# A change to a kernel

A Trainium2 kernel in raw Bass. Each change is traced through the code before it is run; then its result is given, and at the end why.

## The inputs

From the reference program:

~~~python
kernel_name = 'mk_gnn_preln_d2_gnn_r8_0a64fb'
~~~

The reference program's inputs, by name, type and shape:

~~~text
x: float32 [12500, 32]
src: int32 [212500]
dst: int32 [212500]
edge_attr_32: float32 [212500, 32]
edge_attr_4: float32 [212500, 4]
L0_gnn_weight: float32 [32, 32]
L0_gnn_bias: float32 [32]
L1_gnn_W1: float32 [32, 64]
L1_gnn_b1: float32 [64]
L1_gnn_W2: float32 [64, 256]
L1_gnn_b2: float32 [256]
L1_gnn_si_w0: float32 [8, 8]
L1_gnn_si_w1: float32 [8, 8]
~~~

## The kernel

This version passes the check below. Parts that the changes do not touch are left out, as marked.

~~~python
from contextlib import ExitStack
import numpy as np
import concourse.bass as bass
from concourse import mybir
ALU = mybir.AluOpType
ACT = mybir.ActivationFunctionType
F32 = mybir.dt.float32
BF16 = mybir.dt.bfloat16
I32 = mybir.dt.int32
AX = mybir.AxisListType.X
P = 128
N_NODES, N_EDGES = 12500, 212500
FEAT, HID, MUL = 32, 64, 8
BR = 4
BLOCK = P * BR
BLOCKS = -(-N_NODES // BLOCK)
NR = BLOCKS * BR
NODES = P * NR
BR_LOG, BLOCK_LOG = BR.bit_length() - 1, BLOCK.bit_length() - 1
TILES = 8
CHUNK = TILES * P
RING = 4
CHUNKS = -(-N_EDGES // (CHUNK * RING)) * RING
ITERS = CHUNKS // RING
WIN = 68
ACC_W = NODES + WIN
EARLY = 28
EARLY_ITERS = EARLY // RING
A_ITERS = EARLY // 2
A_UNITS = A_ITERS * (RING + 2)
REG_ITERS = ITERS - EARLY_ITERS
UNITS = ((0, 0), (0, 1), (1, 0), (0, 2), (0, 3), (1, 1))
LOOK = 1
N_PARAMS = 8 + RING
EPS = 1e-5
ALPHA, C110, SI_SCALE = 0.25, 1.0 / np.sqrt(3.0), 1.0 / np.sqrt(float(MUL))
HB = 16
QUAD = 4
QUADS = HB // QUAD
HBATCH = CHUNKS * TILES // HB
TABLE_PARTS = 5
PART_BLOCKS = BLOCKS // TABLE_PARTS
EARLY_LINKS = 6
MID_LINKS = 24
MW = 56
GROUP = 16
GROUP_LOG = GROUP.bit_length() - 1
GROUPS = -(-NODES // (P * GROUP))
MADE = TILES - 1
M_ALL = RING * (REG_ITERS - A_ITERS)
def gnn_program(nc, x_rows, src_all, src_chunks, src_rows, dst_all, dst_chunks, edge_t, sh_chunks,
# ... lines 52 to 55 left out
    with ExitStack() as ctx:
        def sb(name, shape, dt=F32):
            return ctx.enter_context(nc.sbuf_tensor(name, shape, dt))
        def sem(name):
            return ctx.enter_context(nc.semaphore(name))
        table1 = nc.dram_tensor("table1", [NODES, FEAT], F32).ap()
        table2 = nc.dram_tensor("table2", [NODES, FEAT], F32).ap()
        bounds = nc.dram_tensor("bounds", [2, CHUNKS], F32).ap()
        ps = ctx.enter_context(nc.psum_tensor("ps", [P, 8, 512], F32))
        W_BANK, R_BANK, H_BANK, S_BANK = 0, 2, 4, 6
        acc_a = sb("acc_a", [P, ACC_W])
        acc_b = sb("acc_b", [P, ACC_W])
        x = sb("x", [P, NR, FEAT])
        xc = sb("xc", [P, NR, FEAT])
        hn = sb("hn", [P, NR, FEAT])
        stat = sb("stat", [P, 4, NR])
# ... lines 72 to 76 left out
        iota_all = sb("iota_all", [P, P])
        part = sb("part", [P, 1])
# ... lines 79 to 81 left out
        onehot = sb("onehot", [P, 2, TILES, WIN])
# ... lines 83 to 85 left out
        hid = sb("hid", [P, 2, 512])
        q = sb("q", [P, 2, 2, 6, 4, MUL])
        vsh = sb("vsh", [P, TILES, MUL, 3])
        prod_a = sb("prod_a", [P, 2, TILES, 128])
        prod_b = sb("prod_b", [P, 2, 4, 4, MUL, MUL])
        msg_b = sb("msg_b", [P, 2, TILES, MW])
        ident = sb("ident", [P, P])
        split_s = sb("split_s", [P, 2, GROUPS, GROUP * FEAT], BF16)
        low = sb("low", [P, CHUNKS])
        first = sb("first", [P, GROUPS])
        w_l0_s = sb("w_l0_s", [FEAT + 1, FEAT + 1])
        b_l0_s = sb("b_l0_s", [P, FEAT])
        w1_s = sb("w1_s", [P, HID])
        b1_s = sb("b1_s", [HID, 1])
        w2_s = sb("w2_s", [P, 4 * MUL * MUL])
        sel_a_s = sb("sel_a_s", [P, FEAT])
        sel_b_s = sb("sel_b_s", [96, FEAT])
        hist = acc_b[:, :].bitcast(BF16)
        T_ALL = CHUNKS * TILES
        o = 0
        dig_p = msg_b[:, :, :, :].rearrange("p b t k -> p (b t k)").bitcast(BF16)[:, 0:T_ALL]
        dig_r, o = hist[:, o:o + T_ALL], o + T_ALL
        oh_p, o = hist[:, o:o + 2 * P * HB].rearrange("p (b q j t) -> p b q j t", b=2, q=QUADS, t=QUAD), o + 2 * P * HB
        oh_r, o = hist[:, o:o + 2 * NR * HB].rearrange("p (b q j t) -> p b q j t", b=2, q=QUADS, t=QUAD), o + 2 * NR * HB
# ... lines 110 to 121 left out
        early_digit = flat_b[:, 0:CHUNK].bitcast(I32)
        early_sel = flat_b[:, CHUNK:CHUNK + TILES * NR].rearrange("p (t r) -> p t r", r=NR)
        early_p = hid[:, :, :].rearrange("p b e -> p (b e)")
        early_r_all = msg_b[:, :, :, :].rearrange("p b t k -> p (b t k)")
        early_r = early_r_all[:, 0:TILES * NR].rearrange("p (t r) -> p t r", r=NR)
# ... lines 127 to 141 left out
        assert after_split + 2 * CHUNKS <= NR * FEAT
        low_i = acc_a[:, 5 * T_ALL:5 * T_ALL + CHUNKS].bitcast(I32)
        flat_q = q[:, :, :, :, :, :].rearrange("p b h g t i -> p (b h g t i)")
        early_g = flat_q[:, 0:TILES * (FEAT + 1)].rearrange("p (t f) -> p t f", f=FEAT + 1)
        later_w = 2 * CHUNKS
        later = early_r_all[0:1, 0:2 * later_w].rearrange("a (b c) -> a b c", b=2)
        early_norm = flat_q[:, TILES * (FEAT + 1):TILES * (FEAT + 2)]
        early_mean = flat_q[:, TILES * (FEAT + 2):TILES * (FEAT + 3)]
        early_x = flat_q[:, TILES * (FEAT + 3):TILES * (2 * FEAT + 3)].rearrange("p (t f) -> p t f", f=FEAT)
        src_loaded, dst_loaded, dstc_loaded, x_loaded, par_loaded = (
            sem(n) for n in ("src_loaded", "dst_loaded", "dstc_loaded", "x_loaded", "par_loaded"))
        bounds_done, bounds_out, bounds_in = sem("bounds_done"), sem("bounds_out"), sem("bounds_in")
        iota_done = sem("iota_done")
        hist_ready, hist_used, degrees_done = sem("hist_ready"), sem("hist_used"), sem("degrees_done")
        dve_chain = sem("dve_chain")
# ... lines 157 to 175 left out
        hidden_psum, hidden_ready = sem("hidden_psum"), sem("hidden_ready")
# ... lines 177 to 190 left out
        def by_block(dram):
            return dram.rearrange("(b p r) f -> p b r f", p=P, r=BR)
        def blocks_of(tile):
            return tile[:, :, :].rearrange("p (b r) f -> p b r f", r=BR)
        def wait(eng, s, value):
            if not isinstance(value, int) or value > 0:
                eng.wait_ge(s, value)
        def over_iterations(eng, body):
            body(0)
            with eng.Fori(1, ITERS - 1) as i:
                body(i)
            body(ITERS - 1)
        def final_blocks(eng, c):
            return eng.value_load(row_i[0:1, 2, bass.ds(c, 1)], min_val=0, max_val=BLOCKS - 1)
        def next_block(eng, done, final, finish):
            with eng.If(final > eng.snap(done, min_val=0, max_val=BLOCKS)):
                finish(eng.snap(done, min_val=0, max_val=BLOCKS - 1))
                eng.reg_add(done, done, 1)
        def other_blocks(eng, done, finish):
            with eng.Fori(eng.snap(done, min_val=0, max_val=BLOCKS - 1), BLOCKS) as b:
                finish(nc.s_assert_within(b, min_val=0, max_val=BLOCKS - 1))
        def counter(eng, name):
            reg = eng.alloc_register(name)
            eng.reg_mov(reg, 0)
            return reg
        def ef_of(j):
            return ef[64 * (j % 2):64 * (j % 2) + 64, 512 * (j // 2):512 * (j // 2) + 512]
        def by_column(staged):
            return staged.rearrange("f (p r) -> f r p", r=BR)
        def block_rows(dram, b):
            return by_block(dram)[:, bass.ds(b, 1), :, :].rearrange("p b r f -> p (b r) f")
        def block_columns(tile, b):
            return tile[:, bass.ds(b * BR, BR), :]
# ... lines 224 to 229 left out
        GATH = 16 * TILES
        def taken(alone):
            return TILES - 1 if alone else TILES
        def landed1(i, alone):
            first_table = GATH * EARLY_ITERS
            if alone:
                return 16 * taken(True) * i + (first_table + GATH * A_ITERS - 16 * taken(True) * (A_ITERS - 1))
            return GATH * i + (first_table + GATH)
        def landed2(i):
            return GATH * i + (landed1(REG_ITERS - 1, True) + GATH)
        def number(i, j):
            return RING * i + (j - RING * A_ITERS)
# ... lines 242 to 245 left out
        def _(sp):
# ... lines 247 to 251 left out
            sp.dma_start(dst_c, dst_chunks.rearrange("(q s) e -> q s e", s=2)).then_inc(dstc_loaded, 16)
            sp.dma_start(dst_i, dst_all).then_inc(dst_loaded, 16)
            sp.dma_start(w_l0_s[:, :], w_l0).then_inc(par_loaded, 16)
            sp.dma_start(b_l0_s[:, :], b_l0.to_broadcast([P, FEAT])).then_inc(par_loaded, 16)
            for j in range(RING):
                sp.dma_start(w1_s[32 * j:32 * j + 32, :], w1).then_inc(par_loaded, 16)
            sp.dma_start(b1_s[:, :], b1).then_inc(par_loaded, 16)
            sp.wait_ge(params_clear, 1)
            sp.dma_start(w2_s[0:HID + 1, :], w2).then_inc(par_loaded, 16)
            sp.dma_start(sel_a_s[:, :], sel_a).then_inc(par_loaded, 16)
            sp.dma_start(sel_b_s[0:64, :], sel_b).then_inc(par_loaded, 16)
            sp.dma_start(sel_b_s[64:96, :], skip_w).then_inc(par_loaded, 16)
            sp.dma_start(ident[:, :], ident_in).then_inc(par_loaded, 16)
            def load0(i):
                for j in range(RING):
                    sp.wait_ge(gathered[j], GATH * (i + 1))
                    sp.dma_start(idx[:, j, :], load_from(src_chunks, RING * i + RING + j)).then_inc(idx_in[j], 16)
            def load_key(c, j):
                row = src_rows[c:c + 1, MADE * P:] if isinstance(c, int) else src_rows[bass.ds(c, 1), MADE * P:]
                sp.dma_start(keys[:, j, :], row.to_broadcast([P, P])).then_inc(keys_in[j], 16)
            def load1(i, alone):
                for j in range(RING):
                    sp.wait_ge(gathered[j], landed1(i, alone))
                    sp.dma_start(idx[:, j, :], load_from(src_chunks, RING * i + (EARLY + RING + j))).then_inc(idx_in[j], 16)
                    if alone:
                        sp.wait_ge(key_ready, number(i, j) + 1)
                        load_key(RING * i + (EARLY + RING + j), j)
            def load_from(dram, c):
                return dram[c] if isinstance(c, int) else dram[bass.ds(c, 1)].rearrange("a p k -> (a p) k")
            with sp.Fori(0, EARLY_ITERS - 1) as i:
                load0(i)
            sp.dma_start(early_src, src_rows[0:1, :].to_broadcast([P, CHUNK])).then_inc(early_src_in, 16)
            load0(EARLY_ITERS - 1)
            sp.wait_ge(bounds_done, 2)
# ... lines 286 to 304 left out
            for j in range(RING):
                sp.wait_ge(gathered[j], landed1(REG_ITERS - 1, True))
                sp.dma_start(idx[:, j, :], src_chunks[j]).then_inc(idx_in[j], 16)
                sp.dma_start(sh[:, j, :, :], sh_chunks[j].rearrange("p (t d) -> p t d", d=4)).then_inc(sh_in[j], 16)
# ... lines 309 to 313 left out
            def store(b):
                sp.wait_ge(out_ready, b + 1)
                sp.dma_start(block_rows(out, b), block_columns(xc, b)).then_inc(out_stored, 16)
# ... lines 317 to 337 left out
            def gather(i, table, iteration, free, tiles=TILES):
                for j in range(RING):
                    pool.wait_ge(idx_in[j], 16 * (iteration + 1))
                    free(RING * i + j, j)
                    pool.sem_inc(slots_opened, 1)
                    for t in range(tiles):
                        pool.indirect_dma_start(
                            out=g[:, j, t, 0:FEAT], out_offset=None, in_=table,
                            in_offset=bass.IndirectOffsetOnAxis(ap=idx[:, j, t:t + 1], axis=0),
                        ).then_inc(gathered[j], 16)
            def kept_four_before(c, j):
                wait(pool, kept, c - RING + 1)
            def used_in(first_unit, per_iteration, position):
                def free(i):
                    return lambda c, j: pool.wait_ge(
                        onehot1_ready, first_unit + per_iteration * i + position[j] + 3)
                return free
# ... lines 355 to 370 left out
        def _(act):
            def square_root(n):
                act.wait_ge(root_asked, n)
                act.activation(root[:, :], stat[:, 1, :], ACT.Sqrt).then_inc(root_given, 1)
            def keep(i):
                for j in range(RING):
                    act.wait_ge(gathered[j], GATH * (i + 1))
                    dest = early[:, bass.ds((RING * i + j) * (TILES * FEAT), TILES * FEAT)]
                    act.activation(dest.rearrange("p (t f) -> p t f", f=FEAT), g[:, j, :, 0:FEAT],
                                   ACT.Copy).then_inc(kept, 1)
# ... lines 381 to 389 left out
            def next_sources(e):
                act.wait_ge(early_digits, e + 1)
                row = src_rows[e + 1:e + 2, :] if isinstance(e, int) else src_rows[bass.ds(e + 1, 1), :]
                act.dma_start(early_src, row.to_broadcast([P, CHUNK])).then_inc(early_src_in, 16)
            with act.Fori(0, EARLY - 1) as e:
                next_sources(e)
            def mid_block(b):
                for k in range(2):
                    act.wait_ge(root_asked, 2 * b + (3 + k))
                    act.activation(root[:, 0:BR], stat[:, 1, 0:BR], ACT.Sqrt).then_inc(root_given, 1)
                act.wait_ge(mid_go, b + 1)
                act.activation(acc_a[0:FEAT + 1, bass.ds(b * BLOCK, BLOCK)],
                               zero[0:FEAT + 1, :].to_broadcast([FEAT + 1, BLOCK]), ACT.Copy).then_inc(acc_a_clear, 1)
                act.wait_ge(table2_ready, b + 1)
                act.dma_start(block_rows(table2, b), block_columns(hn, b)).then_inc(table2_out, 16)
# ... lines 405 to 409 left out
            act.activation(hid[HID:P, :, :].rearrange("p b e -> p (b e)"),
                           zero[HID:P, :].to_broadcast([P - HID, 1024]), ACT.Copy).then_inc(acc_b_clear, 1)
            act.wait_ge(acc_b_clear, 2)
            act.activation(hid[HID:HID + 1, :, :].rearrange("p b e -> p (b e)"),
                           one[HID:HID + 1, :].to_broadcast([1, 1024]), ACT.Copy).then_inc(acc_b_clear, 1)
            blocks1 = counter(act, "act_blocks1")
            with act.Fori(A_ITERS, REG_ITERS) as i:
                next_block(act, blocks1, final_blocks(act, RING * i + (EARLY + LOOK)), mid_block)
            other_blocks(act, blocks1, mid_block)
            act.activation(acc_a[0:FEAT + 1, NODES:ACC_W],
                           zero[0:FEAT + 1, :].to_broadcast([FEAT + 1, WIN]), ACT.Copy).then_inc(acc_a_clear, 1)
            act.wait_ge(acc_b_clear, 3)
            for n in range(-(-NR // 4)):
# ... lines 423 to 426 left out
                act.activation(dest, ps[0:32, S_BANK + n % 2, 0:128 * k].rearrange("f (r p) -> f r p", p=P),
                               ACT.Copy).then_inc(turned_used, 1)
            def relu(i, j, h):
                if isinstance(i, int) and i >= ITERS:
                    return
                act.wait_ge(hidden_psum, 2 * (RING * i + j) + h + 1)
                act.activation(hid[0:HID, h, :], ps[0:HID, H_BANK + h, :], ACT.Relu,
                               bias=b1_s[:, 0:1]).then_inc(hidden_ready, 1)
            def coefs(i, j):
                if isinstance(i, int) and i >= ITERS:
                    return
                c = RING * i + j
                act.wait_ge(gathered[j], landed2(i))
                act.wait_ge(sh_in[j], 16 * (i + 1))
                wait(act, weights_used, 2 * c - 2)
                for t in range(TILES):
                    act.activation(q[:, j % 2, t // 4, 1:5, t % 4, :],
                                   g[:, j, t, 0:FEAT].rearrange("p (g i) -> p g i", i=MUL), ACT.Copy,
                                   scale=sh[:, j, t, 0:1])
                act.activation(q[:, j % 2, :, 5, :, :],
                               g[:, j, :, 0:MUL].rearrange("p (h t) i -> p h t i", h=2), ACT.Copy).then_inc(coefs_ready, 1)
            def after(i, j, n):
                return i + (j + n) // RING, (j + n) % RING
# ... lines 450 to 453 left out
            def steps(i):
                for j in range(RING):
                    relu(*after(i, j, 1), 1)
                    coefs(*after(i, j, 1))
                    relu(*after(i, j, 2), 0)
            over_iterations(act, steps)
        @block.tensor
        def _(pe):
# ... lines 462 to 465 left out
            def count(i):
                for b in range(2):
                    pe.wait_ge(hist_ready, 2 * i + b + 1)
                    for t in range(HB):
                        mm = pe.matmul(deg, oh_p[:, b, t // QUAD, :, t % QUAD],
                                       oh_r[:, b, t // QUAD, :, t % QUAD], start=False, stop=False,
                                       skip_group_check=True)
                    mm.then_inc(hist_used, 1)
            with pe.Fori(0, HBATCH // 2) as i:
                count(i)
            pe.matmul(deg, zero_b, zero_b[:, 0:NR], start=False, stop=True,
                      skip_group_check=True).then_inc(degrees_done, 1)
            def segment_sums(oh, lhs, j, b, done, layer):
                groups = [(lhs[0], 0, 0)] if layer == 0 else [(lhs[0], 0, 0), (lhs[1], 128, 1)]
                for rows, col, _ in groups:
                    for t in range(TILES):
                        r = rows(t)
                        m = r.shape[1]
                        mm = pe.matmul(ps[0:m, S_BANK + b, col:col + WIN], r, oh(t),
                                       start=(t == 0), stop=(t == TILES - 1))
                mm.then_inc(done, 1)
            def window_sums(c, lhs, j, b, done, layer):
                span = pe.value_load(row_i[0:1, 1, bass.ds(c, 1)], min_val=0, max_val=NODES)
                with pe.Fori(0, span + 1, WIN):
                    pe.reg_add(windows[layer], windows[layer], 1)
                    pe.wait_ge(opened[layer], pe.snap(windows[layer]))
                    segment_sums(lambda t: onehot[:, b, t, :], lhs, j, b, done, layer)
            def take(n, c, j, b, rows):
                pe.wait_ge(onehot1_ready, n + 1)
                wait(pe, added1, n - 1)
                window_sums(c, [rows], j, b, seg1_done, 0)
            def early_norms(e):
                pe.wait_ge(early_p_ready, e + 1)
                for t in range(TILES):
                    mm = pe.matmul(ps[:, W_BANK + t // 4, NR * (t % 4):NR * (t % 4 + 1)],
                                   early_p[:, P * t:P * (t + 1)], norm_src[:, :], start=True, stop=True)
                mm.then_inc(early_norm_psum, 1)
            def source_rows(m, b):
                if isinstance(m, int) and m >= M_ALL:
                    return
                pe.wait_ge(source_ready, m + 1)
                wait(pe, row_made, m - 1)
                for k in range(GROUPS):
                    for n in range(3):
                        mm = pe.matmul(ps[:, R_BANK + b, :], source[:, b, k, :], split[n][:, k, :],
                                       start=(k == 0 and n == 0), stop=(k == GROUPS - 1 and n == 2))
                mm.then_inc(rows_psum, 1)
            def beside_early(i):
                for pos, (is_early, k) in enumerate(UNITS):
                    n = len(UNITS) * i + pos
                    if is_early:
                        pe.wait_ge(early_g_ready, 2 * i + k + 1)
                        take(n, 2 * i + k, 0, pos % 2, lambda t: early_g[:, t, :])
                    else:
                        if UNITS[(pos + 1) % len(UNITS)][0]:
                            early_norms(2 * i + UNITS[pos + 1][1])
                        pe.wait_ge(gathered[k], landed1(i, False))
                        take(n, RING * i + (EARLY + k), k, pos % 2, lambda t: g[:, k, t, :])
            def alone(i):
                for j in range(RING):
                    source_rows(number(i, j) + 1, (j + 1) % 2)
                    pe.wait_ge(gathered[j], landed1(i, True))
                    pe.wait_ge(row_made, number(i, j) + 1)
                    take(RING * i + (A_UNITS - RING * A_ITERS + j), RING * i + (EARLY + j), j, j % 2,
                         lambda t: g[:, j, t, :])
                    if j == LOOK:
                        next_block(pe, blocks1, final_blocks(pe, RING * i + (EARLY + LOOK)), mid_block)
            blocks1 = counter(pe, "pe_blocks1")
            def mid_block(b):
                pe.wait_ge(mid_go, b + 1)
                for r in range(BR):
                    mm = pe.matmul(mid_ps[:, r, :], by_column(staged1)[:, r, :],
                                   w_l0_s[:, :], start=True, stop=True)
                mm.then_inc(mid_ready, 1)
            pe.wait_ge(acc_a_clear, 1)
            beside_early(0)
            with pe.Fori(1, A_ITERS) as i:
                beside_early(i)
            pe.wait_ge(par_loaded, 16 * N_PARAMS)
            pe.wait_ge(split_ready, 1)
            source_rows(0, 0)
# ... lines 547 to 551 left out
            for n in range(-(-NR // 4)):
                wait(pe, turned_used, n - 1)
                for r in range(4 * n, min(NR, 4 * n + 4)):
                    k = (r - 4 * n) * P
                    mm = pe.transpose(ps[0:32, S_BANK + n % 2, k:k + P], hn[:, r, :], ident[:, :])
                mm.then_inc(turned, 1)
            def half(i, j, ahead):
                j, h = j + ahead // 2, ahead % 2
                return i + j // RING, j % RING, h
            def beyond(i, j, h):
                return isinstance(i, int) and i >= ITERS
            def hidden(i, j):
                if beyond(i, j, 0):
                    return
                k = 2 * (RING * i + j)
                pe.wait_ge(ef_in[j], 16 * (i + 1))
                wait(pe, hidden_ready, k)
                for at in (0, 256):
                    for h in range(2):
                        row = 64 * (j % 2) + 32 * h
                        mm = pe.matmul(ps[0:HID, H_BANK + h, at:at + 256], w1_s[row:row + 32, :],
                                       ef[row:row + 32, 512 * (j // 2) + at:512 * (j // 2) + at + 256], start=True,
                                       stop=True, tile_position=(row, 0))
                mm.then_inc(hidden_psum, 2)
            def weights(i, j, h):
                if beyond(i, j, h):
                    return
                k = 2 * (RING * i + j) + h
                pe.wait_ge(hidden_ready, k + 1)
                wait(pe, weights_used, k - 1)
                for t in range(4):
                    mm = pe.matmul(w_ps[h][:, t, :], hid[:, h, P * t:P * t + P], w2_s[:, :], start=True, stop=True)
                mm.then_inc(weights_ready, 1)
            def messages_of(b):
                return [lambda t: prod_a[:, b, t, :], lambda t: msg_b[:, b, t, :]]
            def layer2(i):
                for j in range(RING):
                    c = RING * i + j
                    b = j % 2
                    weights(*half(i, j, 2))
                    weights(*half(i, j, 3))
                    hidden(i + (j + 2) // RING, (j + 2) % RING)
                    pe.wait_ge(messages_ready, c + 1)
                    wait(pe, added2, c - 1)
                    window_sums(c, messages_of(b), j, b, seg2_done, 1)
                    if j == LOOK:
                        next_block(pe, blocks2, final_blocks(pe, RING * i + (LOOK - 1)), out_block)
# ... lines 599 to 605 left out
            def out_block(b):
                pe.wait_ge(fin_go, b + 1)
                for r in range(BR):
                    pe.matmul(fin_ps[:, r, :], by_column(staged2[0])[:, r, :], sel_a_s[:, :],
                              start=True, stop=False)
                    mm = pe.matmul(fin_ps[:, r, :], by_column(staged2[1])[:, r, :], sel_b_s[:, :],
                                   start=False, stop=True)
                mm.then_inc(fin_ready, 1)
            over_iterations(pe, layer2)
            other_blocks(pe, blocks2, out_block)
        @block.vector
        def _(dve):
# ... lines 618 to 625 left out
            def link(ins):
                chain[0] += 1
                ins.then_inc(dve_chain, 1)
                dve.wait_ge(dve_chain, chain[0])
            def rows(ap, n):
                return ap[:, :, None].to_broadcast([P, NR, n])
# ... lines 632 to 645 left out
            def centre(x, xc, hn, link=link, number=None):
                n = x.shape[1]
                total, v = stat[:, 0, 0:n], stat[:, 1, 0:n]
                link(dve.tensor_reduce(total, x, AX, ALU.add))
                link(dve.tensor_scalar(v, total, -1.0 / FEAT, None, ALU.mult))
                link(dve.tensor_tensor(xc, x, v[:, :, None].to_broadcast([P, n, FEAT]), ALU.add))
                link(dve.tensor_tensor(hn, xc, xc, ALU.mult))
                link(dve.tensor_reduce(total, hn, AX, ALU.add))
                link(dve.tensor_scalar(v, total, 1.0 / FEAT, EPS, ALU.mult, ALU.add))
                rsqrt(v, stat[:, 2, 0:n], link, number)
# ... lines 656 to 668 left out
                                   ALU.logical_shift_left))
            link(dve.scalar_tensor_tensor(out=src_r, in0=src_i, scalar=BR - 1, in1=src_b,
                                          op0=ALU.bitwise_and, op1=ALU.bitwise_or))
            link(dve.tensor_scalar(low_i, src_i.rearrange("p (c t) -> p c t", t=TILES)[:, :, MADE],
                                   GROUP - 1, None, ALU.bitwise_and))
            link(dve.tensor_copy(low[:, :], low_i))
            for k in range(GROUPS):
                link(dve.tensor_scalar(first[:, k:k + 1], part[:, :], float(P * k), None, ALU.add))
            link(dve.tensor_copy(dig_p, src_p))
            link(dve.tensor_copy(dig_r, src_r))
            def count(i):
                for b in range(2):
                    n = 2 * i + b
                    wait(dve, hist_used, n - 1)
                    for iota, dig, oh, m in ((iota_p, dig_p, oh_p, P), (iota_r, dig_r, oh_r, NR)):
                        for k in range(QUADS):
                            ins = dve.tensor_tensor(
                                oh[:, b, k, :, :], iota,
                                dig[:, None, bass.ds(n * HB + k * QUAD, QUAD)].to_broadcast([P, m, QUAD]),
                                ALU.is_equal)
                    ins.then_inc(hist_ready, 1)
# ... lines 690 to 696 left out
            for k in range(TABLE_PARTS):
                part_r = slice(k * PART_BLOCKS * BR, (k + 1) * PART_BLOCKS * BR)
                dve.scalar_tensor_tensor(
                    out=hn[:, part_r, :], in0=xc[:, part_r, :], scalar=0.0,
                    in1=norm_src[:, part_r, None].to_broadcast([P, PART_BLOCKS * BR, FEAT]),
                    op0=ALU.max, op1=ALU.mult).then_inc(table1_ready, 1)
            dve.memset(whole[:, GROUPS - 1, :], 0.0).then_inc(whole_clear, 1)
            dve.wait_ge(dstc_loaded, 16)
            dve.tensor_reduce(mm_c[:, 0, :], dst_c, AX, ALU.min).then_inc(bounds_done, 1)
            dve.tensor_reduce(mm_c[:, 1, :], dst_c, AX, ALU.max).then_inc(bounds_done, 1)
            dve.wait_ge(dst_loaded, 16)
            link(dve.tensor_copy(dst_rel[:, :], dst_i))
# ... lines 709 to 720 left out
                link(dve.tensor_tensor(later[:, 1 - k, 0:CHUNKS], later[:, k, 0:CHUNKS],
                                       later[:, k, shift:shift + CHUNKS], ALU.min))
                shift, k = 2 * shift, 1 - k
            link(dve.tensor_copy(row_i[:, 2, :], later[:, k, 0:CHUNKS]))
            link(dve.tensor_scalar(row_i[:, 2, :], row_i[:, 2, :], BLOCK_LOG, None, ALU.logical_shift_right))
            dve.sem_inc(rows_ready, 1)
            def make_onehot(c, b, done):
                dve.tensor_tensor(onehot[:, b, :, :], iota_all[:, None, 0:WIN].to_broadcast([P, TILES, WIN]),
                                  dst_rel[:, bass.ds(c * TILES, TILES)][:, :, None].to_broadcast([P, TILES, WIN]),
                                  ALU.is_equal).then_inc(done, 1)
            def add_sums(at, b, layer, done):
                if layer == 0:
                    parts = [(acc_a, FEAT + 1, 0)]
                else:
                    parts = [(acc_a, P, 0), (acc_b, MW, 128)]
                for acc, m, col in parts:
                    here = acc[0:m, bass.ds(at, WIN)]
                    ins = dve.tensor_tensor(here, here, ps[0:m, S_BANK + b, col:col + WIN], ALU.add)
                ins.then_inc(done, 1)
            def bounds_of(c):
                return (dve.value_load(row_i[0:1, 0, bass.ds(c, 1)], min_val=0, max_val=NODES - 1),
                        dve.value_load(row_i[0:1, 1, bass.ds(c, 1)], min_val=0, max_val=NODES))
            def wait_sums(layer):
                dve.reg_add(sums[layer], sums[layer], 1)
                dve.wait_ge((seg1_done, seg2_done)[layer], dve.snap(sums[layer]))
            def more_windows(c, b, base, span, layer):
                with dve.If(span > WIN - 1):
                    dve.reg_add(copied, copied, 1)
                    dve.tensor_copy(dst_x[:, :], dst_rel[:, bass.ds(c * TILES, TILES)]).then_inc(x_copied, 1)
                    with dve.Fori(WIN, span + 1, WIN) as off:
                        dve.wait_ge(x_copied, dve.snap(copied))
                        dve.reg_add(extra, extra, 1)
                        n = dve.snap(extra)
                        dve.tensor_scalar(dst_x[:, :], dst_x[:, :], -float(WIN), None, ALU.add).then_inc(x_shifted, 1)
                        dve.wait_ge(x_shifted, n)
                        dve.tensor_tensor(onehot[:, b, :, :], iota_all[:, None, 0:WIN].to_broadcast([P, TILES, WIN]),
                                          dst_x[:, :, None].to_broadcast([P, TILES, WIN]),
                                          ALU.is_equal).then_inc(opened[layer], 1)
                        wait_sums(layer)
                        at = nc.s_assert_within(base + off, min_val=0, max_val=NODES - 1)
                        add_sums(at, b, layer, x_added)
                        dve.wait_ge(x_added, n)
            def make_source(m, j, b, load):
                if isinstance(m, int) and m >= M_ALL:
                    return
                dve.wait_ge(keys_in[j], 16 * (load + 1))
                wait(dve, source_ready, m)
                dve.tensor_scalar(key, keys[:, j, :], GROUP_LOG, None, ALU.logical_shift_right).then_inc(key_ready, 1)
                dve.wait_ge(key_ready, m + 1)
                for k in range(0, GROUPS, 2):
                    n = min(2, GROUPS - k)
                    ins = dve.tensor_tensor(source[:, b, k:k + n, :], key[:, None, :].to_broadcast([P, n, P]),
                                            first[:, k:k + n, None].to_broadcast([P, n, P]), ALU.is_equal)
                ins.then_inc(source_ready, 1)
            def choose(m, c, j, b):
                if isinstance(m, int) and m >= M_ALL:
                    return
                dve.wait_ge(rows_psum, m + 1)
                dve.scalar_tensor_tensor(
                    out=chosen.rearrange("p f b -> p b f"),
                    in0=iota_all[:, 0:GROUP, None].to_broadcast([P, GROUP, FEAT]), scalar=low[:, bass.ds(c, 1)],
                    in1=ps[:, R_BANK + b, :].rearrange("p (b f) -> p b f", f=FEAT),
                    op0=ALU.is_equal, op1=ALU.mult).then_inc(chosen_ready, 1)
                dve.wait_ge(chosen_ready, m + 1)
                dve.tensor_reduce(g[:, j, MADE, 0:FEAT], chosen, AX, ALU.add).then_inc(row_made, 1)
            def next_rows(i, j):
                m = number(i, j)
                i1, j1 = i + (j + 1) // RING, (j + 1) % RING
                i2, j2 = i + (j + 2) // RING, (j + 2) % RING
                make_source(m + 2, j2, j % 2, i2 - A_ITERS)
                choose(m + 1, RING * i1 + (EARLY + j1), j1, (j + 1) % 2)
            def early_onehots(e):
                dve.wait_ge(early_src_in, 16 * (e + 1))
                dve.tensor_scalar(early_digit, early_src, BR_LOG, P - 1, ALU.logical_shift_right,
                                  ALU.bitwise_and).then_inc(early_digits, 1)
                dve.wait_ge(early_digits, e + 1)
                dve.tensor_scalar(early_p, early_digit, part[:, 0:1], None,
                                  ALU.is_equal).then_inc(early_p_ready, 1)
                dve.tensor_tensor(early_r, iota_all[:, None, 0:NR].to_broadcast([P, TILES, NR]),
                                  dig_r[:, bass.ds(e * TILES, TILES)][:, :, None].to_broadcast([P, TILES, NR]),
                                  ALU.is_equal).then_inc(early_r_ready, 1)
                dve.wait_ge(kept, EARLY)
                dve.tensor_copy(early_x, early[:, bass.ds(e * (TILES * FEAT), TILES * FEAT)].rearrange(
                    "p (t f) -> p t f", f=FEAT)).then_inc(early_chain, 1)
                dve.wait_ge(early_chain, EARLY_LINKS * e + 1)
                dve.tensor_reduce(early_mean, early_x, AX, ALU.add).then_inc(early_chain, 1)
                dve.wait_ge(early_chain, EARLY_LINKS * e + 2)
                dve.tensor_scalar(early_mean, early_mean, -1.0 / FEAT, None, ALU.mult).then_inc(early_chain, 1)
                dve.wait_ge(early_chain, EARLY_LINKS * e + 3)
                dve.tensor_tensor(early_x, early_x, early_mean[:, :, None].to_broadcast([P, TILES, FEAT]),
                                  ALU.add).then_inc(early_chain, 1)
            def early_rows(e):
                dve.wait_ge(early_norm_psum, e + 1)
                dve.wait_ge(early_r_ready, e + 1)
                for b in range(2):
                    half = slice(4 * b, 4 * b + 4)
                    ins = dve.tensor_tensor(early_sel[:, half, :], early_r[:, half, :],
                                            ps[:, W_BANK + b, 0:4 * NR].rearrange("p (t r) -> p t r", r=NR), ALU.mult)
                ins.then_inc(early_chain, 1)
                dve.wait_ge(early_chain, EARLY_LINKS * e + 5)
                dve.tensor_reduce(early_norm, early_sel, AX, ALU.add).then_inc(early_chain, 1)
                dve.wait_ge(early_chain, EARLY_LINKS * e + 6)
                dve.scalar_tensor_tensor(
                    out=early_g[:, :, 0:FEAT],
                    in0=early_x,
                    scalar=0.0, in1=early_norm[:, :, None].to_broadcast([P, TILES, FEAT]),
                    op0=ALU.max, op1=ALU.mult).then_inc(early_g_ready, 1)
            def take(n, c, b):
                base, span = bounds_of(c)
                wait_sums(0)
                wait(dve, added1, n)
                add_sums(base, b, 0, added1)
                more_windows(c, b, base, span, 0)
                dve.sem_inc(opened[0], 1)
            def beside_early(i):
                for pos, (is_early, k) in enumerate(UNITS):
                    nxt_i, nxt_pos = (i, pos + 1) if pos + 1 < len(UNITS) else (i + 1, 0)
                    nxt_early, nxt_k = UNITS[nxt_pos]
                    if nxt_early:
                        early_onehots(2 * i + nxt_k)
                    make_onehot(2 * i + nxt_k if nxt_early else RING * nxt_i + (EARLY + nxt_k),
                                1 - pos % 2, onehot1_ready)
                    if is_early:
                        early_rows(2 * i + k)
                    take(len(UNITS) * i + pos, 2 * i + k if is_early else RING * i + (EARLY + k), pos % 2)
# ... lines 846 to 855 left out
                        def block_of_sums(b):
                            dve.wait_ge(added1, n + 1)
                            dve.sem_inc(sums_there, 1)
                            mid_block(b)
                        next_block(dve, blocks1, final, block_of_sums)
            early_r_ready, early_chain = sem("early_r_ready"), sem("early_chain")
# ... lines 862 to 864 left out
                def link(ins):
                    step[0] += 1
                    ins.then_inc(mid_chain, 1)
                    dve.wait_ge(mid_chain, b * MID_LINKS + step[0])
# ... lines 869 to 891 left out
            with dve.Fori(1, A_ITERS) as i:
                beside_early(i)
            dve.wait_ge(par_loaded, 16 * N_PARAMS)
            dve.wait_ge(table1_out, 16 * TABLE_PARTS)
            dve.wait_ge(whole_in, 32)
# ... lines 897 to 909 left out
            link(dve.tensor_scalar(w2_s[:, 64:256], w2_s[:, 64:256], float(ALPHA), None, ALU.mult))
            dve.tensor_scalar(sel_b_s[64:96, :], sel_b_s[64:96, :], float(SI_SCALE), None,
                              ALU.mult).then_inc(weights_scaled, 1)
            def d_coefs(i, j):
                c = RING * i + j
                b = j % 2
                make_onehot(c, b, onehot2_ready)
                dve.wait_ge(coefs_ready, c + 1)
                dve.tensor_tensor(vsh[:, :, :, :], g[:, j, :, MUL:FEAT].rearrange("p t (m i) -> p t i m", m=3),
                                  sh[:, j, :, None, 1:4].to_broadcast([P, TILES, MUL, 3]),
                                  ALU.mult).then_inc(vsh_ready, 1)
                dve.wait_ge(vsh_ready, c + 1)
                dve.tensor_reduce(q[:, b, :, 0, :, :], vsh[:, :, :, :].rearrange("p (h t) i m -> p h t i m", h=2),
                                  AX, ALU.add).then_inc(d_ready, 1)
            onehot2_ready = sem("onehot2_ready")
            def products(c, j, h):
                k = 2 * c + h
                b = j % 2
                w = w_ps[h]
                qt = q[:, b, h, :, :, :]
                here = prod_b[:, h, :, :, :, :]
                dve.wait_ge(weights_ready, k + 1)
                dve.tensor_tensor(
                    here[:, 0:3, :, :, :].rearrange("p m t o i -> p m t (o i)"),
                    w[:, None, :, 128:192].to_broadcast([P, 3, 4, MUL * MUL]),
                    qt[:, 2:5, :, None, :].to_broadcast([P, 3, 4, MUL, MUL]), ALU.mult)
                dve.tensor_tensor(
                    here[:, 3, :, :, :],
                    w[:, :, 192:256].rearrange("p t (o i) -> p t o i", i=MUL),
                    qt[:, 5, :, None, :].to_broadcast([P, 4, MUL, MUL]), ALU.mult).then_inc(prodb_ready, 1)
                if h == 0:
                    dve.wait_ge(d_ready, c + 1)
                dve.tensor_tensor(
                    prod_a[:, b, 4 * h:4 * h + 4, :].rearrange("p t (g i o) -> p g t i o", g=2, o=MUL),
                    w[:, :, 0:128].rearrange("p t (g i o) -> p g t i o", g=2, o=MUL),
                    qt[:, 0:2, :, :, None].to_broadcast([P, 2, 4, MUL, MUL]), ALU.mult).then_inc(weights_used, 1)
                dve.wait_ge(prodb_ready, k + 1)
                dve.tensor_reduce(
                    msg_b[:, b, 4 * h:4 * h + 4, 0:32].rearrange("p t (g o) -> p g t o", o=MUL),
                    here, AX, ALU.add).then_inc(reduced, 1)
            def finish_messages(c, j):
                b = j % 2
                dve.wait_ge(reduced, 2 * c + 2)
                dve.tensor_tensor(
                    msg_b[:, b, :, 32:56].rearrange("p t (m o) -> p t m o", m=3),
                    msg_b[:, b, :, None, 24:32].to_broadcast([P, TILES, 3, MUL]),
                    sh[:, j, :, 1:4, None].to_broadcast([P, TILES, 3, MUL]), ALU.mult).then_inc(messages_ready, 1)
            def join_sums(c, b, base, span):
                wait_sums(1)
                wait(dve, added2, c)
                add_sums(base, b, 1, added2)
                more_windows(c, b, base, span, 1)
                dve.sem_inc(opened[1], 1)
# ... lines 963 to 987 left out
            def stage(b):
                dve.tensor_copy(staged2[0], acc_a[:, bass.ds(b * BLOCK, BLOCK)])
                dve.tensor_copy(staged2[1], acc_b[0:96, bass.ds(b * BLOCK, BLOCK)]).then_inc(fin_go, 1)
            def out_block(b):
                dve.wait_ge(fin_ready, b + 1)
                dve.tensor_tensor(block_columns(xc, b), block_columns(x, b), fin_ps, ALU.add).then_inc(out_ready, 1)
            d_coefs(0, 0)
            products(0, 0, 0)
            dve.wait_ge(turned_used, -(-NR // 4))
            dve.wait_ge(acc_a_clear, BLOCKS + 2)
            over_iterations(dve, layer2)
            join_sums(CHUNKS - 1, (CHUNKS - 1) % 2, *bounds_of(CHUNKS - 1))
            dve.wait_ge(added2, CHUNKS)
            def last_blocks(b):
                stage(b)
                out_block(b)
            other_blocks(dve, blocks2, last_blocks)
def selections():
    a = np.zeros((P, FEAT), np.float32)
    b = np.zeros((64, FEAT), np.float32)
    for o in range(MUL):
        a[o::MUL, o] = 1.0
        for m in range(3):
            b[m * MUL + o, MUL + 3 * o + m] = 1.0
            b[32 + m * MUL + o, MUL + 3 * o + m] = 1.0
    return a, b
def kernel(x, src, dst, edge_attr_32, edge_attr_4, L0_gnn_weight, L0_gnn_bias, L1_gnn_W1, L1_gnn_b1,
# ... lines 1015 to 1027 left out
    mm = MUL * MUL
# ... lines 1029 to 1058 left out
    aps = {k: nc.dram_tensor(k, v.shape, mybir.dt.from_np(v.dtype), kind="ExternalInput").ap()
           for k, v in arrays.items()}
    out = nc.dram_tensor("out", (NODES, FEAT), F32, kind="ExternalOutput").ap()
# ... lines 1062 to 1065 left out
~~~

## The check

Each version is built for the chip and then run in the instruction-level simulator with its race detector on. The run must end, and the outputs must be finite and agree with the reference within bounds. A version can fail by a data race, a semaphore race, a deadlock, NaN or inf, wrong values, a read of memory that it has not written, or a refusal by the build. The simulator fills memory that was never written with NaN and refuses most reads of bytes that still belong to an earlier tile.

## Change 1, to the kernel above

~~~diff
--- before.py
+++ after.py
@@ -31,7 +31,7 @@
 REG_ITERS = ITERS - EARLY_ITERS
 UNITS = ((0, 0), (0, 1), (1, 0), (0, 2), (0, 3), (1, 1))
 LOOK = 1
-N_PARAMS = 8 + RING
+N_PARAMS = 9 + RING
 EPS = 1e-5
 ALPHA, C110, SI_SCALE = 0.25, 1.0 / np.sqrt(3.0), 1.0 / np.sqrt(float(MUL))
 HB = 16
@@ -62,7 +62,7 @@
         table2 = nc.dram_tensor("table2", [NODES, FEAT], F32).ap()
         bounds = nc.dram_tensor("bounds", [2, CHUNKS], F32).ap()
         ps = ctx.enter_context(nc.psum_tensor("ps", [P, 8, 512], F32))
-        W_BANK, R_BANK, H_BANK, S_BANK = 0, 2, 4, 6
+        W_BANK, R_BANK, H_BANK, C_BANK, S_BANK = 0, 2, 4, 5, 6
         acc_a = sb("acc_a", [P, ACC_W])
         acc_b = sb("acc_b", [P, ACC_W])
         x = sb("x", [P, NR, FEAT])
@@ -92,14 +92,19 @@
         ident = sb("ident", [P, P])
         split_s = sb("split_s", [P, 2, GROUPS, GROUP * FEAT], BF16)
         low = sb("low", [P, CHUNKS])
-        first = sb("first", [P, GROUPS])
         w_l0_s = sb("w_l0_s", [FEAT + 1, FEAT + 1])
         b_l0_s = sb("b_l0_s", [P, FEAT])
         w1_s = sb("w1_s", [P, HID])
-        b1_s = sb("b1_s", [HID, 1])
+        b1_s = sb("b1_s", [2 * HID, 1])
         w2_s = sb("w2_s", [P, 4 * MUL * MUL])
         sel_a_s = sb("sel_a_s", [P, FEAT])
         sel_b_s = sb("sel_b_s", [96, FEAT])
+        consts = ps[:, C_BANK, :]
+        iota_ps = consts[:, 0:NR]
+        first_ps = consts[:, NR:NR + GROUPS]
+        part_ps = consts[:, NR + GROUPS:NR + GROUPS + 1]
+        mean_ps = consts[:, NR + 16:NR + 16 + TILES]
+        norm_ps = consts[:, NR + 24:NR + 24 + TILES]
         hist = acc_b[:, :].bitcast(BF16)
         T_ALL = CHUNKS * TILES
         o = 0
@@ -145,9 +150,7 @@
         early_g = flat_q[:, 0:TILES * (FEAT + 1)].rearrange("p (t f) -> p t f", f=FEAT + 1)
         later_w = 2 * CHUNKS
         later = early_r_all[0:1, 0:2 * later_w].rearrange("a (b c) -> a b c", b=2)
-        early_norm = flat_q[:, TILES * (FEAT + 1):TILES * (FEAT + 2)]
-        early_mean = flat_q[:, TILES * (FEAT + 2):TILES * (FEAT + 3)]
-        early_x = flat_q[:, TILES * (FEAT + 3):TILES * (2 * FEAT + 3)].rearrange("p (t f) -> p t f", f=FEAT)
+        early_x = flat_q[:, TILES * (FEAT + 1):TILES * (2 * FEAT + 1)].rearrange("p (t f) -> p t f", f=FEAT)
         src_loaded, dst_loaded, dstc_loaded, x_loaded, par_loaded = (
             sem(n) for n in ("src_loaded", "dst_loaded", "dstc_loaded", "x_loaded", "par_loaded"))
         bounds_done, bounds_out, bounds_in = sem("bounds_done"), sem("bounds_out"), sem("bounds_in")
@@ -255,7 +258,8 @@
             sp.dma_start(b_l0_s[:, :], b_l0.to_broadcast([P, FEAT])).then_inc(par_loaded, 16)
             for j in range(RING):
                 sp.dma_start(w1_s[32 * j:32 * j + 32, :], w1).then_inc(par_loaded, 16)
-            sp.dma_start(b1_s[:, :], b1).then_inc(par_loaded, 16)
+            for h in range(2):
+                sp.dma_start(b1_s[HID * h:HID * h + HID, :], b1).then_inc(par_loaded, 16)
             sp.wait_ge(params_clear, 1)
             sp.dma_start(w2_s[0:HID + 1, :], w2).then_inc(par_loaded, 16)
             sp.dma_start(sel_a_s[:, :], sel_a).then_inc(par_loaded, 16)
@@ -430,8 +434,9 @@
                 if isinstance(i, int) and i >= ITERS:
                     return
                 act.wait_ge(hidden_psum, 2 * (RING * i + j) + h + 1)
-                act.activation(hid[0:HID, h, :], ps[0:HID, H_BANK + h, :], ACT.Relu,
-                               bias=b1_s[:, 0:1]).then_inc(hidden_ready, 1)
+                half = slice(HID * h, HID * h + HID)
+                act.activation(hid[0:HID, h, :], ps[half, H_BANK, :], ACT.Relu,
+                               bias=b1_s[half, 0:1]).then_inc(hidden_ready, 1)
             def coefs(i, j):
                 if isinstance(i, int) and i >= ITERS:
                     return
@@ -569,9 +574,9 @@
                 for at in (0, 256):
                     for h in range(2):
                         row = 64 * (j % 2) + 32 * h
-                        mm = pe.matmul(ps[0:HID, H_BANK + h, at:at + 256], w1_s[row:row + 32, :],
+                        mm = pe.matmul(ps[HID * h:HID * h + HID, H_BANK, at:at + 256], w1_s[row:row + 32, :],
                                        ef[row:row + 32, 512 * (j // 2) + at:512 * (j // 2) + at + 256], start=True,
-                                       stop=True, tile_position=(row, 0))
+                                       stop=True, tile_position=(row, HID * h))
                 mm.then_inc(hidden_psum, 2)
             def weights(i, j, h):
                 if beyond(i, j, h):
@@ -672,8 +677,10 @@
             link(dve.tensor_scalar(low_i, src_i.rearrange("p (c t) -> p c t", t=TILES)[:, :, MADE],
                                    GROUP - 1, None, ALU.bitwise_and))
             link(dve.tensor_copy(low[:, :], low_i))
+            link(dve.tensor_copy(iota_ps, iota_all[:, 0:NR]))
+            link(dve.tensor_copy(part_ps, part[:, :]))
             for k in range(GROUPS):
-                link(dve.tensor_scalar(first[:, k:k + 1], part[:, :], float(P * k), None, ALU.add))
+                link(dve.tensor_scalar(first_ps[:, k:k + 1], part[:, :], float(P * k), None, ALU.add))
             link(dve.tensor_copy(dig_p, src_p))
             link(dve.tensor_copy(dig_r, src_r))
             def count(i):
@@ -725,7 +732,7 @@
             link(dve.tensor_scalar(row_i[:, 2, :], row_i[:, 2, :], BLOCK_LOG, None, ALU.logical_shift_right))
             dve.sem_inc(rows_ready, 1)
             def make_onehot(c, b, done):
-                dve.tensor_tensor(onehot[:, b, :, :], iota_all[:, None, 0:WIN].to_broadcast([P, TILES, WIN]),
+                dve.tensor_tensor(onehot[:, b, :, :], iota_ps[:, None, 0:WIN].to_broadcast([P, TILES, WIN]),
                                   dst_rel[:, bass.ds(c * TILES, TILES)][:, :, None].to_broadcast([P, TILES, WIN]),
                                   ALU.is_equal).then_inc(done, 1)
             def add_sums(at, b, layer, done):
@@ -770,7 +777,7 @@
                 for k in range(0, GROUPS, 2):
                     n = min(2, GROUPS - k)
                     ins = dve.tensor_tensor(source[:, b, k:k + n, :], key[:, None, :].to_broadcast([P, n, P]),
-                                            first[:, k:k + n, None].to_broadcast([P, n, P]), ALU.is_equal)
+                                            first_ps[:, k:k + n, None].to_broadcast([P, n, P]), ALU.is_equal)
                 ins.then_inc(source_ready, 1)
             def choose(m, c, j, b):
                 if isinstance(m, int) and m >= M_ALL:
@@ -794,20 +801,20 @@
                 dve.tensor_scalar(early_digit, early_src, BR_LOG, P - 1, ALU.logical_shift_right,
                                   ALU.bitwise_and).then_inc(early_digits, 1)
                 dve.wait_ge(early_digits, e + 1)
-                dve.tensor_scalar(early_p, early_digit, part[:, 0:1], None,
+                dve.tensor_tensor(early_p, early_digit, part_ps.to_broadcast([P, CHUNK]),
                                   ALU.is_equal).then_inc(early_p_ready, 1)
-                dve.tensor_tensor(early_r, iota_all[:, None, 0:NR].to_broadcast([P, TILES, NR]),
+                dve.tensor_tensor(early_r, iota_ps[:, None, :].to_broadcast([P, TILES, NR]),
                                   dig_r[:, bass.ds(e * TILES, TILES)][:, :, None].to_broadcast([P, TILES, NR]),
                                   ALU.is_equal).then_inc(early_r_ready, 1)
                 dve.wait_ge(kept, EARLY)
                 dve.tensor_copy(early_x, early[:, bass.ds(e * (TILES * FEAT), TILES * FEAT)].rearrange(
                     "p (t f) -> p t f", f=FEAT)).then_inc(early_chain, 1)
                 dve.wait_ge(early_chain, EARLY_LINKS * e + 1)
-                dve.tensor_reduce(early_mean, early_x, AX, ALU.add).then_inc(early_chain, 1)
+                dve.tensor_reduce(mean_ps, early_x, AX, ALU.add).then_inc(early_chain, 1)
                 dve.wait_ge(early_chain, EARLY_LINKS * e + 2)
-                dve.tensor_scalar(early_mean, early_mean, -1.0 / FEAT, None, ALU.mult).then_inc(early_chain, 1)
+                dve.tensor_scalar(mean_ps, mean_ps, -1.0 / FEAT, None, ALU.mult).then_inc(early_chain, 1)
                 dve.wait_ge(early_chain, EARLY_LINKS * e + 3)
-                dve.tensor_tensor(early_x, early_x, early_mean[:, :, None].to_broadcast([P, TILES, FEAT]),
+                dve.tensor_tensor(early_x, early_x, mean_ps[:, :, None].to_broadcast([P, TILES, FEAT]),
                                   ALU.add).then_inc(early_chain, 1)
             def early_rows(e):
                 dve.wait_ge(early_norm_psum, e + 1)
@@ -818,12 +825,12 @@
                                             ps[:, W_BANK + b, 0:4 * NR].rearrange("p (t r) -> p t r", r=NR), ALU.mult)
                 ins.then_inc(early_chain, 1)
                 dve.wait_ge(early_chain, EARLY_LINKS * e + 5)
-                dve.tensor_reduce(early_norm, early_sel, AX, ALU.add).then_inc(early_chain, 1)
+                dve.tensor_reduce(norm_ps, early_sel, AX, ALU.add).then_inc(early_chain, 1)
                 dve.wait_ge(early_chain, EARLY_LINKS * e + 6)
                 dve.scalar_tensor_tensor(
                     out=early_g[:, :, 0:FEAT],
                     in0=early_x,
-                    scalar=0.0, in1=early_norm[:, :, None].to_broadcast([P, TILES, FEAT]),
+                    scalar=0.0, in1=norm_ps[:, :, None].to_broadcast([P, TILES, FEAT]),
                     op0=ALU.max, op1=ALU.mult).then_inc(early_g_ready, 1)
             def take(n, c, b):
                 base, span = bounds_of(c)
~~~

### Trace

1. The hunks, in order.
- `N_PARAMS` goes from 8 + RING to 9 + RING, that is 12 to 13; it sets the waits on `par_loaded`.
- `C_BANK` = 5 is a new name; `S_BANK` stays 6.
- `first` (SBUF) is removed, `b1_s` grows from 64 to 128 partitions, and five views of PSUM bank 5 appear: `iota_ps`, `first_ps`, `part_ps`, `mean_ps`, `norm_ps`.
- `early_norm` and `early_mean` leave `flat_q`; `early_x` moves down.
- `b1` is loaded by two DMAs.
- `relu` reads `ps[half, H_BANK, :]` with the bias from `b1_s[half]`.
- `hidden` writes both halves into bank 4 at partitions 0-63 and 64-127, with column tile `HID * h`.
- The Vector engine copies iota and part into bank 5 and builds `first_ps` there.
- `make_onehot`, `make_source`, `early_onehots` and `early_rows` take one operand from, or write to, bank 5.

2. The layout of bank 5. BLOCKS = ceil(12500/512) = 25, so NR = 100 and NODES = 12800; GROUPS = ceil(12800/2048) = 7. `iota_ps` is columns 0:100, `first_ps` 100:107, `part_ps` 107:108, `mean_ps` 116:124 and `norm_ps` 124:132. They are disjoint and inside 512 columns. `iota_ps[:, None, 0:WIN]` needs 68 of 100 columns.

3. Is the count on `par_loaded` right? The printed DMAs are `w_l0`, `b_l0`, four `w1`, two `b1`, `w2`, `sel_a`, `sel_b`, `skip_w` and `ident`: 2 + 4 + 2 + 5 = 13. The tensor queue and the Vector engine wait for 16 * 13 = 208, which is the full total. Neither waits for a partial sum in the printed lines. `relu` reads `b1_s` only after `hidden_psum`, which the tensor queue increments after its own wait for 208. Both halves of `b1_s` are written: rows 0-63 and 64-127.

4. Who else touches bank 5? Before the change `hidden` wrote `H_BANK + h`, so h = 1 filled all 512 columns of bank 5 in layer 2. After it, h = 1 goes to bank 4. The printed users of PSUM are `W_BANK + t // 4` and `W_BANK + b` (0, 1), `R_BANK + b` (2, 3), `H_BANK` (4) and `S_BANK + b` or `S_BANK + n % 2` (6, 7). None reaches 5. `w_ps[h][:, t, :]` has 4 × 256 fp32 per half, two banks each; where it, `deg`, `mid_ps` and `fin_ps` are placed is left out. `fin_ps` works alongside layer 2, when the old code filled banks 4 and 5 with hidden values, so bank 5 would have been an impossible home for it. For `deg` and `mid_ps` the deciding lines are left out, and no guess is made.

5. `hidden` and `relu` over trips. For chunk 0, `wait(pe, hidden_ready, 0)` does not wait; four matmuls write bank 4, at 0 then at 256 for each half, and `hidden_psum` becomes 2. `relu(0,0,0)` wants 1 and `relu(0,0,1)` wants 2. For chunk 1, the tensor queue wants `hidden_ready` >= 2, so both reads of chunk 0 have completed before bank 4 is rewritten. A middle chunk c = 100 wants 200, and the last chunk wants 2c likewise. Could ScalarE read half 0 while TensorE still writes half 1, now that they share a bank? The increment of 2 sits on the last of the four matmuls, and matmuls complete in program order, so no write remains in flight when a `relu` starts. The next write waits for all earlier `relu` calls. No engine pair overlaps on bank 4.

6. Two row tiles in one bank. h = 0 uses row tile 64 * (j % 2) and h = 1 uses the one 32 further, and the matmuls may run together. The Trainium skill's PSUM page quotes AWS that different row tiles may not access the same bank at the same time; the measured error there is for one bank and one quadrant, and each bank in each partition is described as a separate RAM. Here h = 0 covers quadrants 0 and 1, h = 1 quadrants 2 and 3. No partition is shared. The two matmuls with the same row tile (at 0 and 256) go through the same array rows in order. By the measured rule there is no collision; the broad wording of the quotation leaves some doubt, which stays as a residue.

7. Do the `start=True` flags harm anything? A `start` clears written bits over the bank on the quadrants that the output touches. The matmul at 256 clears the bits left by the one at 0 in the same quadrants, but data stays and no later matmul accumulates on bank 4. `consts` lies in bank 5 and is written by the Vector engine, which neither sets nor needs the bits.

8. Tile position. Output partitions 64-127 begin at 64 and the tile is `(row, 64)`; `ef` and `w1_s` start at `row`. Row and column match the operands' starts, as TensorE requires. M = 64 from column 64 ends at 128. This is legal.

9. The shifted activation. Input `ps[64:128]` and bias `b1_s[64:128]` start at 64, and the output `hid[0:64, 1, :]` starts at 0. All are 64 partitions at quadrant boundaries. The Trainium skill does not say that a ScalarE input and output must start on the same partition. The result places half 1 on rows 0-63, where `weights` reads `hid[:, h, ...]` against `w2_s`, so values stay the same.

10. Two PSUM inputs in one Vector instruction would read the second as zeros, so each changed one is checked. `make_onehot`: `iota_ps` with `dst_rel` (SBUF). `make_source`: `key` with `first_ps`; the definition of `key` is left out. `early_p`: `early_digit` is a view of `flat_b`, with `part_ps`. `early_r`: `iota_ps` with `dig_r`, a view of `acc_b`. The centring: `early_x` (SBUF) with `mean_ps`. The final product: `early_x` with `norm_ps`. `early_sel` has its PSUM input from `W_BANK` and `early_r` in SBUF. `choose`, which reads `R_BANK`, keeps `iota_all` in SBUF. Each has at most one visible PSUM tensor.

11. Writes into PSUM by the Vector engine must have 4-byte elements; `ps` is F32, so `iota_ps`, `part_ps`, `first_ps`, `mean_ps` and `norm_ps` meet that. `early_p` mixes int32 and fp32; the engine converts integers to fp32, and 0..127 is exact. `part_ps.to_broadcast([P, CHUNK])` has the same form as `zero[...].to_broadcast`.

12. Are the constants written before they are read? `link(dve.tensor_copy(iota_ps, ...))`, the copy to `part_ps` and the seven `first_ps` writes each increment `dve_chain` and wait for it, on the same queue, before `count` and every reader. `part` was already read at that point for `first`. The wait that covers `iota_all` there is left out.

13. `mean_ps` and `norm_ps` per early chunk: the copy is link 1, reduce 2, scale 3, add 4, `early_sel` 5, `early_norm` 6, with waits 6e+1, 6e+2, 6e+3, 6e+5 and 6e+6. For e = 0 these are 1, 2, 3, 5, 6; for e = 27 they start at 163. Every read of `mean_ps` or `norm_ps` follows a wait for its writer. Only their address changed.

14. `early_x` is now `flat_q` 264:520. `early_g` is 0:264, and q holds 768 elements, so there is no overlap and the footprint shrinks inside the former 536.

15. Weighing. No fault is visible. The riskiest access is the pair of row tiles sharing bank 4, closed by `ps[HID * h:HID * h + HID, H_BANK, at:at + 256]`, which keeps the halves in different quadrants, and by `wait(pe, hidden_ready, k)`. What remains is the unseen placement of `deg` and `mid_ps`. The forecast is a pass.

Verdict before the run: it passes the check (chance of passing: 75 in 100).

### Result

The version passed the check. It also gave the right result on a Trainium2 chip.

## Why change 1 passed

A near version failed with a data race:

~~~text
PsumBankConflict: PSUM bank conflict (core 0): PE WRITE(ps) and the earlier DVE READ(ps) both use PSUM bank 7, partitions 0-31, and nothing orders them: the earlier instruction is DVE instruction #905 and engine PE is only synchronized with DVE instructions through #904.
Prior Instruction I-4545 : DVE TensorTensor out=[dt.float32@msg_b_set:[[896, 128], [1, 800]]] in=[dt.float32@ps_set+3840:[[4096, 128], [0, 8], [1, 100]], dt.bfloat16@acc_b_set:[[25736, 128], [1, 8], [0, 100]]] op=AluOpType.is_equal  update:S[early_r_ready]++1
[cut]
~~~

From that version to this one (the hunks that bear on the fault; 5 others are left out):

~~~diff
--- before.py
+++ after.py
@@ -63,5 +63,5 @@
         bounds = nc.dram_tensor("bounds", [2, CHUNKS], F32).ap()
         ps = ctx.enter_context(nc.psum_tensor("ps", [P, 8, 512], F32))
-        W_BANK, R_BANK, H_BANK, S_BANK = 0, 2, 4, 6
+        W_BANK, R_BANK, H_BANK, C_BANK, S_BANK = 0, 2, 4, 5, 6
         acc_a = sb("acc_a", [P, ACC_W])
         acc_b = sb("acc_b", [P, ACC_W])
@@ -96,9 +96,9 @@
         b_l0_s = sb("b_l0_s", [P, FEAT])
         w1_s = sb("w1_s", [P, HID])
-        b1_s = sb("b1_s", [HID, 1])
+        b1_s = sb("b1_s", [2 * HID, 1])
         w2_s = sb("w2_s", [P, 4 * MUL * MUL])
         sel_a_s = sb("sel_a_s", [P, FEAT])
         sel_b_s = sb("sel_b_s", [96, FEAT])
-        consts = ps[:, S_BANK + 1, 256:512]
+        consts = ps[:, C_BANK, :]
         iota_ps = consts[:, 0:NR]
         first_ps = consts[:, NR:NR + GROUPS]
@@ -434,6 +435,7 @@
                     return
                 act.wait_ge(hidden_psum, 2 * (RING * i + j) + h + 1)
-                act.activation(hid[0:HID, h, :], ps[0:HID, H_BANK + h, :], ACT.Relu,
-                               bias=b1_s[:, 0:1]).then_inc(hidden_ready, 1)
+                half = slice(HID * h, HID * h + HID)
+                act.activation(hid[0:HID, h, :], ps[half, H_BANK, :], ACT.Relu,
+                               bias=b1_s[half, 0:1]).then_inc(hidden_ready, 1)
             def coefs(i, j):
                 if isinstance(i, int) and i >= ITERS:
@@ -573,7 +575,7 @@
                     for h in range(2):
                         row = 64 * (j % 2) + 32 * h
-                        mm = pe.matmul(ps[0:HID, H_BANK + h, at:at + 256], w1_s[row:row + 32, :],
+                        mm = pe.matmul(ps[HID * h:HID * h + HID, H_BANK, at:at + 256], w1_s[row:row + 32, :],
                                        ef[row:row + 32, 512 * (j // 2) + at:512 * (j // 2) + at + 256], start=True,
-                                       stop=True, tile_position=(row, 0))
+                                       stop=True, tile_position=(row, HID * h))
                 mm.then_inc(hidden_psum, 2)
             def weights(i, j, h):
~~~

The easiest place to break was the choice of bank for the constants that the Vector engine now reads from PSUM. The near version kept them in a sums bank, `ps[:, S_BANK + 1, 256:512]`, so `iota_ps` began at 7 * 512 + 256 = 3840, the offset in the message. #905 is the `early_r` compare, identified by `update:S[early_r_ready]`. In `beside_early` the tensor queue calls `early_norms`, which waits for `early_p_ready` (likely #904), and then `take` with `pos % 2` = 1 writes sums to bank 7. Nothing makes it wait for `early_r`. The PE writer is likely `segment_sums`; the part of the message that is shown does not name its line. Its columns 0:68 are disjoint from `iota_ps`, but the rule, in the message and in the PSUM skill page, goes by bank and quadrant, not by column.

This version sets `consts = ps[:, C_BANK, :]`, bank 5, which no printed TensorE or ScalarE line touches. That bank is free because `ps[HID * h:HID * h + HID, H_BANK, at:at + 256]` stacks both hidden halves in bank 4. Its reuse for the next chunk is guarded by `wait(pe, hidden_ready, k)`, and the halves lie in different quadrants.

The trace in hindsight. The forecast was right. Step 4 decided it: it listed the printed users of each bank and found none on bank 5, which is the property that the near version lacked. It did not trace the early overlap of `early_r` with `take`, but the separation of banks closes that too. Steps 5 and 6 close the move of the hidden halves to bank 4. The placement of `deg`, `mid_ps` and `w_ps` and the definition of `key` rested on left-out lines; the passing run shows no conflict from them. The doubt of step 6, two row tiles in one bank on different quadrants, and that of step 9, the shifted activation, are settled for this kernel by the correct chip run, not by the simulator pass.

To carry over. When constants for VectorE move into PSUM, list every TensorE write and every ScalarE read or write of that bank and quadrant during their whole life: disjoint columns in a bank that TensorE keeps writing give no protection, while a bank freed of other users does.
